# A change to a kernel

A Trainium2 kernel in raw Bass. Each change is traced through the code before it is run; then its result is given, and at the end why.

## The inputs

From the reference program:

~~~python
kernel_name = 'mk_gnn_preln_d4_gnn_r32_5a6da7'
~~~

The reference program's inputs, by name, type and shape:

~~~text
x: float32 [50000, 128]
src: int32 [25000]
dst: int32 [25000]
edge_attr_4: float32 [25000, 4]
L0_gnn_a_i: float32 [128]
L0_gnn_a_j: float32 [128]
L0_gnn_W: float32 [128, 128]
L1_gnn_agg_W: float32 [128, 128]
L1_gnn_agg_b: float32 [128]
L1_gnn_edge_W1: float32 [4, 128]
L1_gnn_edge_b1: float32 [128]
L1_gnn_edge_W2: float32 [128, 1]
L1_gnn_edge_b2: float32 [1]
L1_gnn_upd_W1: float32 [256, 128]
L1_gnn_upd_b1: float32 [128]
L1_gnn_upd_W2: float32 [128, 128]
L1_gnn_upd_b2: float32 [128]
L1_gnn_ln_g: float32 [128]
L1_gnn_ln_b: float32 [128]
L1_gnn_res_W: float32 [128, 128]
L2_gnn_W: float32 [128, 128]
L3_gnn_eps: float32 [1]
L3_gnn_W1: float32 [128, 256]
L3_gnn_b1: float32 [256]
L3_gnn_W2: float32 [256, 128]
L3_gnn_b2: float32 [128]
~~~

## The kernel

This version passes the check below. Parts that the changes do not touch are left out, as marked.

~~~python
from contextlib import ExitStack, contextmanager
import concourse.bass as bass
from concourse import mybir
F32 = mybir.dt.float32
BF16 = mybir.dt.bfloat16
I32 = mybir.dt.int32
ALU = mybir.AluOpType
ACT = mybir.ActivationFunctionType
N = 50000
E = 25000
D = 128
P = 125
ET = E // P
K = 4
EG = ET // K
NG = N // (P * K)
# ... lines 17 to 19 left out
W = 3
# ... lines 21 to 25 left out
class Steps:
    def __init__(self, eng, sem, base, passed, between=()):
        self.eng, self.sem, self.value, self.passed, self.between = eng, sem, base, passed, list(between)
    def __call__(self, ins):
        ins.then_inc(self.sem, 1)
        self.value = self.value + 1
        if self.between:
            self.between.pop(0)()
        self.eng.wait_ge(self.sem, self.value)
    def rest(self):
        for emit in self.between:
            emit()
# ... lines 38 to 47 left out
def roots(dve, step, s, last, lo, hi):
    step(last)
    dve.sem_inc(step.passed, 1)
    for k in range(lo, hi):
        last = dve.bn_aggr(s.mv[:, k, :], s.st[:, k, :])
    step(last)
    v, a, y = (x[:, lo:hi] for x in (s.v, s.a, s.y))
    step(dve.tensor_scalar(v, s.mv[:, lo:hi, 1], EPS, None, ALU.add))
    step(dve.tensor_scalar(a.bitcast(I32), v.bitcast(I32), 1, None, ALU.logical_shift_right))
    step(dve.tensor_scalar(y.bitcast(I32), a.bitcast(I32), -1.0, float(MAGIC), ALU.mult, ALU.add))
    for n in range(3):
        step(dve.scalar_tensor_tensor(a, y, -0.5, y, ALU.mult, ALU.mult))
        step(dve.tensor_tensor(a, a, v, ALU.mult))
        last = dve.scalar_tensor_tensor(y, a, 1.5, y, ALU.add, ALU.mult)
        if n < 2:
            step(last)
    return last
def minus_mean_over_root(dve, s, lo, hi):
    return dve.scalar_tensor_tensor(s.nmr[:, lo:hi], s.mv[:, lo:hi, 0], -1.0, s.y[:, lo:hi], ALU.mult, ALU.mult)
# ... lines 67 to 75 left out
def wait(eng, s, value):
    if not isinstance(value, int) or value > 0:
        eng.wait_ge(s, value)
def there(g, n):
    return not isinstance(g, int) or 0 <= g < n
def program(nc, stop, a, out):
    with ExitStack() as whole:
        bank = [whole.enter_context(nc.psum_tensor(f"bank{i}", [128, 512], F32)) for i in range(8)]
# ... lines 84 to 130 left out
        with semaphores(nc, whole, last=True) as sem:
# ... lines 132 to 137 left out
def semaphores(nc, whole, last=False):
    with ExitStack() as ctx:
# ... lines 140 to 148 left out
        with nc.Block() as block:
            def clear(eng, part):
                for s in list(known.values())[part::5]:
# ... lines 152 to 174 left out
def prepare(nc, a, sem, sb, bank, ident, dst_t, src_t, key_t, prev_t, end_t, add_t, row_t):
    with ExitStack() as ctx:
        loaded, made, step_s = sem("p_loaded"), sem("p_made"), sem("p_step")
# ... lines 178 to 180 left out
        spares = -(-ET // (W * K))
        spare = sb("spare", [P, spares * W * K], F32, ctx)
        isend = sb("isend", [P, ET], F32, ctx)
        tmp = sb("tmp", [P, ET], F32, ctx)
        with nc.Block() as block:
            @block.sync
            def _(sp):
                sp.dma_start(dst_t[:, :], a["dst_t"]).then_inc(loaded, 16)
                sp.dma_start(src_t[:, :], a["src_t"]).then_inc(loaded, 16)
                sp.dma_start(nxt_i[0:P - 1, :], a["dst_t"][1:P, :]).then_inc(loaded, 16)
                sp.dma_start(nxt_i[P - 1:P, 0:ET - 1], a["dst_t"][0:1, 1:ET]).then_inc(loaded, 16)
                sp.dma_start(nxt_i[P - 1:P, ET - 1:ET], a["dst_t"][P - 1:P, ET - 1:ET]).then_inc(loaded, 16)
                sp.dma_start(prev_i[:, 1:ET], a["dst_t"][P - 1:P, 0:ET - 1].broadcast_to([P, ET - 1])).then_inc(loaded, 16)
            @block.gpsimd
            def _(pool):
                pool.memset(ident[:, :], 0.0).then_inc(made, 1)
                pool.wait_ge(made, 1)
                pool.affine_select(out=ident[:, :], in_=ident[:, :], compare_op=ALU.not_equal, fill=1.0,
                                   base=0, pattern=[[-1, 128]], channel_multiplier=1).then_inc(made, 1)
                pool.iota(row_t[:, :], pattern=[[GC, EG], [1, K]], base=0, channel_multiplier=K)
                pool.iota(spare[:, :], pattern=[[0, spares], [P, W * K]], base=N,
                          channel_multiplier=1, allow_small_or_imprecise_dtypes=True).then_inc(made, 1)
            @block.vector
            def _(dve):
                step = Steps(dve, step_s, 0, None)
                dve.wait_ge(loaded, 96)
# ... lines 207 to 210 left out
                dve.wait_ge(made, 3)
                step(dve.tensor_scalar(tmp[:, :], prev_t[:, :], 1.0, ident[0:P, P - 1:P], ALU.add, ALU.mult))
# ... lines 213 to 215 left out
                step(dve.scalar_tensor_tensor(tmp[:, :], key_t[:, :], float(SKIP), isend[:, :], ALU.subtract, ALU.mult))
                step(dve.tensor_scalar(end_t[:, :], tmp[:, :], float(SKIP), None, ALU.add))
                step(dve.tensor_tensor(tmp[:, :], key_t[:, :], spare[:, 0:ET], ALU.subtract))
                step(dve.tensor_tensor(nxt[:, :], tmp[:, :], isend[:, :], ALU.mult))
                step(dve.tensor_tensor(add_t[:, :], nxt[:, :], spare[:, 0:ET], ALU.add))
def edge_rows(nc, a, sem, sb, bank, agg0, agg1, x3, means3, ends, h_dst, si, sj, src_p, dst_p, ew_t):
    with ExitStack() as ctx:
# ... lines 223 to 225 left out
        R = 4
# ... lines 227 to 229 left out
        ln = [Stats(t_, f"ln{b}", 2 * K) for b in range(2)]
# ... lines 231 to 237 left out
        b2 = t_("b2", [P, 1])
# ... lines 239 to 243 left out
        staged, stats, relued, dots, copied, step_s, hid_mm, hid_done, ew_mm = (
            sem("a_" + s) for s in ("staged", "stats", "relued", "dots", "copied", "step", "hid_mm", "hid_done", "ew_mm"))
# ... lines 246 to 248 left out
        with nc.Block() as block:
            @block.sync
            def _(sp):
# ... lines 252 to 259 left out
                sp.dma_start(b2[:, :], row("L1_gnn_edge_b2").broadcast_to([P, 1])).then_inc(consts, 16)
# ... lines 261 to 265 left out
                def supply(j, b, i):
                    wait(sp, hid_mm, j - 1)
# ... lines 268 to 273 left out
            def _(pool):
# ... lines 275 to 277 left out
                def gather(j, b, i):
                    wait(pool, relued, 2 * K * (j - R + 1))
# ... lines 280 to 290 left out
            def _(dve):
                dve.wait_ge(consts, 128)
                def dot(j, c):
                    def one(k, o, h, v):
                        ins = dve.scalar_tensor_tensor(junk[:, o + k, :], h, 1.0, v[:, :], ALU.mult, ALU.mult,
                                                       accum_out=sc[c][:, o + k:o + k + 1])
                        if o and k == K - 1:
                            ins.then_inc(dots, 1)
                    return ([lambda k=k: one(k, 0, h_dst[:, ds((j * K + k) * D, D)], ai) for k in range(K)]
                            + [lambda k=k: one(k, K, hs[c][:, k, :], aj) for k in range(K)])
                def scores(j, b, i, between=()):
                    c = b % 2
                    step = Steps(dve, step_s, j * STATS, passed, between)
                    dve.wait_ge(gathered[b], 128 * (i + 1))
                    for k in range(2 * K):
                        last = moments(dve, ln[c], k, xg[b][:, k, :])
                    step(roots(dve, step, ln[c], last, 0, 2 * K))
                    minus_mean_over_root(dve, ln[c], 0, 2 * K).then_inc(stats, 1)
                    step.rest()
                def group(j, b, i):
                    c = b % 2
                    dve.wait_ge(relued, 2 * K * (j + 1))
                    wait(dve, copied, j - 1)
                    if there(j + 2, EG):
                        scores(j + 2, (b + 2) % R, i + (b + 2) // R, dot(j, c))
                    else:
                        for emit in dot(j, c):
                            emit()
# ... lines 319 to 325 left out
            def _(act):
                act.wait_ge(consts, 128)
                def relu(j, b, i):
                    c = b % 2
                    act.wait_ge(stats, j + 1)
                    wait(act, dots, j - 1)
                    for k in range(2 * K):
                        o = h_dst[:, ds((j * K + k) * D, D)] if k < K else hs[c][:, k - K, :]
                        act.activation(o, xg[b][:, k, :], ACT.Relu, bias=ln[c].nmr[:, k:k + 1],
                                       scale=ln[c].rstd[:, k:k + 1]).then_inc(relued, 1)
# ... lines 336 to 339 left out
                act.activation(ew_t[:, :], bank[2][0:P, 0:ET], ACT.Sigmoid, bias=b2[:, 0:1])
# ... lines 341 to 357 left out
def softmax(nc, sem, sb, bank, ident, si, sj, dst_p, alpha, earlier, spare):
    with ExitStack() as ctx:
# ... lines 360 to 363 left out
        row = {n: t_("row_" + n, [1, 128]) for n in
               ("k0", "kl", "cont", "on", "g_on", "g_cont", "onb", "g_onb", "g_contb", "edge", "run", "enter", "rev")}
        step_s, rows_s, cols_s, e1, e2, made = (sem("s_" + n) for n in ("step", "rows", "cols", "e1", "e2", "made"))
        counts = {"step": 0, "t": 0}
        jobs = []
        with nc.Block() as block:
            @block.gpsimd
            def _(pool):
                pool.memset(earlier[:, :, :, :], 1.0).then_inc(made, 1)
                pool.wait_ge(made, 1)
# ... lines 374 to 376 left out
                last.then_inc(made, 1)
                pool.iota(spare[:, :], pattern=[[P, K]], base=N, channel_multiplier=1,
                          allow_small_or_imprecise_dtypes=True).then_inc(made, 1)
            @block.vector
            def _(dve):
                step = Steps(dve, step_s, 0, None)
# ... lines 383 to 396 left out
                step(dve.scalar_tensor_tensor(e[:, :], f[:, :], 0.01, f[:, :], ALU.mult, ALU.max))
# ... lines 398 to 400 left out
                step(dve.tensor_scalar(gate[:, :], same[:, :], 1.0, BIG, ALU.subtract, ALU.mult))
# ... lines 402 to 408 left out
                step(dve.tensor_tensor(r["on"], r["edge"], r["cont"], ALU.mult))
                step(dve.tensor_scalar(r["g_on"], r["on"], 1.0, BIG, ALU.subtract, ALU.mult))
                step(dve.tensor_scalar(r["g_cont"], r["cont"], 1.0, BIG, ALU.subtract, ALU.mult))
                step(dve.memset(r["g_contb"], -BIG))
                step(dve.tensor_copy(row["g_contb"][0:1, 0:P - 1], row["g_cont"][0:1, 1:P]))
                step(dve.tensor_scalar(r["onb"], r["edge"], 1.0, BIG, ALU.subtract, ALU.mult))
                step(dve.tensor_tensor(r["g_onb"], r["g_contb"], r["onb"], ALU.min))
                def back_max(x, res):
                    step(dve.tensor_tensor_scan(f2[:, ::-1], gate_b[:, ::-1], x[:, ::-1], -BIG, ALU.add, ALU.max))
                    to_row(row["edge"], f2[:, 0:1])
                    step(dve.tensor_tensor_scan(row["run"][0:1, P - 1::-1], row["g_onb"][0:1, P - 1::-1],
                                                row["edge"][0:1, P - 1::-1], -BIG, ALU.add, ALU.max))
                    step(dve.memset(r["enter"], -BIG))
                    step(dve.tensor_tensor(row["enter"][0:1, 0:P - 1], row["run"][0:1, 1:P], row["g_contb"][0:1, 0:P - 1], ALU.add))
                    to_col(row["enter"])
                    step(dve.tensor_tensor_scan(res[:, ::-1], gate_b[:, ::-1], x[:, ::-1], cols[:, 0:1], ALU.add, ALU.max))
                step(dve.tensor_tensor_scan(f[:, :], gate[:, :], e[:, :], -BIG, ALU.add, ALU.max))
                to_row(row["edge"], f[:, ET - 1:ET])
                step(dve.tensor_tensor_scan(r["run"], r["g_on"], r["edge"], -BIG, ALU.add, ALU.max))
                step(dve.memset(r["enter"], -BIG))
                step(dve.tensor_tensor(row["enter"][0:1, 1:P], row["run"][0:1, 0:P - 1], row["g_cont"][0:1, 1:P], ALU.add))
# ... lines 430 to 434 left out
                step(dve.tensor_tensor_scan(f[:, :], same[:, :], w[:, :], 0.0, ALU.mult, ALU.add))
                to_row(row["edge"], f[:, ET - 1:ET])
                step(dve.tensor_tensor_scan(r["run"], r["on"], r["edge"], 0.0, ALU.mult, ALU.add))
                step(dve.memset(r["enter"], 0.0))
                step(dve.tensor_tensor(row["enter"][0:1, 1:P], row["run"][0:1, 0:P - 1], row["cont"][0:1, 1:P], ALU.mult))
                to_col(row["enter"])
                step(dve.tensor_tensor_scan(f[:, :], same[:, :], w[:, :], cols[:, 0:1], ALU.mult, ALU.add))
                back_max(f, bk)
                step(dve.reciprocal(f[:, :], bk[:, :]))
                step(dve.tensor_tensor(alpha[:, :], w[:, :], f[:, :], ALU.mult))
# ... lines 445 to 449 left out
            def _(pe):
                for n, kind in enumerate(jobs):
# ... lines 452 to 456 left out
class Place:
# ... lines 458 to 462 left out
    def set(self, dve, g, b, half, t):
        wait(dve, self.placed[b % 2], 16 * self.n * half)
# ... lines 465 to 476 left out
def scatter_by_source(nc, a, sem, sb, bank, agg0, h_dst, alpha, src_p, earlier, spare, end_t, row_t, ends):
    with ExitStack() as ctx:
# ... lines 479 to 483 left out
        cnt, pick, diff = ([t_(f"{n}{b}", [P, K]) for b in range(2)] for n in ("cnt", "pick", "diff"))
# ... lines 485 to 487 left out
        keys_in = [sem(f"b_keys_in{b}") for b in range(2)]
# ... lines 489 to 493 left out
        with nc.Block() as block:
            @block.sync
            def _(sp):
                def load_keys(j, b, i):
                    wait(sp, msgs, j - 1)
                    sp.dma_start(keyrow[b][:, :], a["src_p"][ds(j * K, K), :].rearrange("(o k) p -> o (k p)", o=1)
                                 .broadcast_to([P, GC])).then_inc(keys_in[b], 16)
                over(sp, EG, 2, 1, load_keys)
            @block.gpsimd
            def _(pool):
                def scatter(j, b, i):
# ... lines 505 to 509 left out
                    wait(pool, added, 64 * j)
# ... lines 511 to 519 left out
            def _(dve):
                dve.tensor_copy(key[:, :], src_p[:, :]).then_inc(first, 1)
                dve.wait_ge(first, 1)
                def group(j, b, i):
                    place.set(dve, j, b, i, j * K)
                    step = Steps(dve, step_s, j * 4, passed)
                    wait(dve, summed, j - 1)
                    dve.wait_ge(keys_in[b], 16 * (i + 1))
                    for k in range(K):
                        t = j * K + k
                        dve.tensor_scalar(msg[b][:, k, :], h_dst[:, ds(t * D, D)], alpha[:, ds(t, 1)], None, ALU.mult)
# ... lines 531 to 533 left out
                    for k in range(K):
                        last = dve.scalar_tensor_tensor(junk[:, k, :], same[b][:, k, :], 1.0,
                                                        earlier[:, k, :, :].rearrange("p j q -> p (j q)"),
                                                        ALU.mult, ALU.mult, accum_out=cnt[b][:, k:k + 1])
                    step(last)
                    dve.tensor_scalar(pick[b][:, :], cnt[b][:, :], 0.5, None, ALU.is_lt)
                    step(dve.tensor_tensor(diff[b][:, :], key[:, ds(j * K, K)], spare[:, :], ALU.subtract))
                    step(dve.tensor_tensor(cnt[b][:, :], diff[b][:, :], pick[b][:, :], ALU.mult))
                    wait(dve, added, 64 * (j - 1))
                    dve.tensor_tensor(idx[b][:, :], cnt[b][:, :], spare[:, :], ALU.add).then_inc(indices, 1)
                over(dve, EG, 2, 1, group)
            @block.scalar
            def _(act):
                def sums_out(j, b, i):
                    act.wait_ge(summed, j + 1)
                    wait(act, added, 64 * (j - 1))
# ... lines 550 to 552 left out
            def _(pe):
                def sums(j, b, i):
                    pe.wait_ge(msgs, j + 1)
                    wait(pe, totals, j - 1)
# ... lines 557 to 562 left out
def layer0_nodes(nc, a, sem, sb, bank, ident, agg0, x1, node_rows, end_t, row_t, ends):
    with ExitStack() as ctx:
        t_ = lambda name, shape, dt=F32: sb("c_" + name, shape, dt, ctx)
        R = 6
# ... lines 567 to 574 left out
        loaded = [sem(f"c_loaded{b}") for b in range(R)]
# ... lines 576 to 581 left out
        with nc.Block() as block:
            @block.sync
            def _(sp):
                sp.dma_start(w[:, :], a["L0_gnn_W"]).then_inc(w_in, 16)
                def load(g, b):
                    sp.dma_start(ag[b][:, :, :], node_rows(agg0, g)).then_inc(loaded[b], 16)
                    sp.dma_start(x[b][:, :, :], node_rows(a["x"], g)).then_inc(loaded[b], 16)
# ... lines 589 to 599 left out
            def _(pe):
                def turn(g, b, i):
                    pe.wait_ge(loaded[b], 32 * (i + 1))
# ... lines 603 to 605 left out
                def product(g, b, i):
# ... lines 607 to 609 left out
                    wait(pe, act_done, g - 1)
# ... lines 611 to 618 left out
            def _(dve):
                dve.wait_ge(w_in, 16)
                dve.tensor_tensor(wi[:, :], w[:, :], ident[:, :], ALU.add).then_inc(w_made, 1)
                def evacuate(g, b, i):
                    dve.wait_ge(turned, g + 1)
                    wait(dve, mm, g - 1)
                    dve.tensor_copy(at[b % 2][:, :], bank[b % 2][:, 0:GC]).then_inc(turned_out, 1)
                def add_rows(g, b, i):
                    dve.wait_ge(act_done, g + 1)
                    wait(dve, stored[b], 16 * i)
                    dve.tensor_tensor(flat(z[b]), flat(y[b % 2]), flat(x[b]), ALU.add).then_inc(sums, 1)
                def group(g, b, i):
                    place.set(dve, g, b, R // 2 * i + b // 2, 2 * g + 2 - b % 2)
                    evacuate(g, b, i)
                    if there(g - 1, NG):
                        add_rows(g - 1, (b - 1) % R, i if b else i - 1)
                over(dve, NG, R, 1, group)
                add_rows(NG - 1, (NG - 1) % R, (NG - 1) // R)
            @block.scalar
            def _(act):
                def gelu(g, b, i):
                    act.wait_ge(mm, g + 1)
                    wait(act, sums, g - 1)
                    act.activation(flat(y[b % 2]), bank[2 + b % 2][0:P, 0:K * D], ACT.Gelu).then_inc(act_done, 1)
                over(act, NG, R, 1, gelu)
            @block.gpsimd
            def _(pool):
                over(pool, NG, 2, 1, lambda g, b, i: place.write(pool, g, b, passed))
                place.end(pool, NG)
def edges(nc, a, sem, sb, bank, layer, ident, x, agg, src_t, key_t, prev_t, to_t, ew_t, ends=None, ends_t=None):
    with ExitStack() as ctx:
        nm = f"e{layer}_"
        t_ = lambda name, shape, dt=F32: sb(nm + name, shape, dt, ctx)
        R = 6
        LAG = 2 if layer == 2 else 1
        AHEAD = 2 if layer == 3 else 1
        B = AHEAD + 1
        ring, three, two = range(R), range(W), range(2)
        xg = [t_(f"xg{b}", [P, K, D]) for b in ring]
        from_i = [t_(f"from_i{b}", [P, K], I32) for b in ring]
        to_i = [t_(f"to_i{b}", [P, K], I32) for b in three]
        keyrow = [t_(f"keyrow{b}", [P, GC], I32) for b in two]
        same = [t_(f"same{b}", [P, K, P]) for b in range(B)]
        carry = [t_(f"carry{b}", [P, K, P]) for b in range(B)]
        ln = [Stats(t_, f"ln{b}", 2 * K) for b in three] if layer == 3 else [Stats(t_, f"ln{b}", K) for b in two]
        msg = [t_(f"msg{b}", [P, K, D + 1]) for b in three]
        run = [t_(f"run{b}", [P, K, D + 1]) for b in range(B)]
        cnt = [t_(f"cnt{b}", [P, K]) for b in two]
        res = [t_(f"res{b}", [P, K, D]) for b in three]
        if layer == 1:
            h = [t_(f"h{b}", [P, K, D]) for b in two]
            ht = [t_(f"ht{b}", [D, GC]) for b in two]
            m = [t_(f"m{b}", [P, K, D]) for b in two]
            bias, part = t_("bias", [65, D]), t_("part", [65, D])
            split, ones = t_("split", [65, D], BF16), t_("ones", [65, P], BF16)
        if layer != 3:
            w = t_("w", [D, D])
        if layer == 2:
            rt = [t_(f"rt{b}", [D, GC]) for b in two]
        gathered = [sem(f"{nm}gathered{b}", pool=True) for b in ring]
        keys_in = [sem(f"{nm}keys_in{b}") for b in two]
        written = [sem(f"{nm}written{b}", pool=layer != 3) for b in three]
        passed = sem("passed")
        ready, from_set, to_set, step_s, stats, relued, matrices, run_mm, run_out, results = (
            sem(nm + s) for s in ("ready", "from_set", "to_set", "step", "stats", "relued", "matrices", "run_mm",
                                  "run_out", "results"))
# ... lines 685 to 689 left out
        if layer == 1:
            silued, msgs, made, made_s = (sem(nm + s) for s in ("silued", "msgs", "made", "made_s"))
# ... lines 692 to 694 left out
        with nc.Block() as block:
            @block.sync
            def _(sp):
# ... lines 698 to 702 left out
                def load_keys(j, b, i):
                    wait(sp, matrices, j - 1)
                    sp.dma_start(keyrow[b][:, :], a["dst_rows"][ds(j * K, K), :].rearrange("(o k) p -> o (k p)", o=1)
                                 .broadcast_to([P, GC])).then_inc(keys_in[b], 16)
                def store(j, b):
                    sp.wait_ge(results, j + 1)
                    sp.dma_start(agg[ds(j * GC, GC), :].rearrange("(p k) d -> p k d", k=K), res[b % W][:, :, :]).then_inc(written[b % W], 16)
# ... lines 710 to 713 left out
                if layer == 3:
# ... lines 715 to 719 left out
                    for s in three:
                        sp.wait_ge(written[s], 16 * len(range(s, EG, W)))
# ... lines 722 to 724 left out
            def _(pool):
                def gather(j, b):
                    wait(pool, relued, K * (j - R + 1))
# ... lines 728 to 734 left out
                def write(j, b):
                    pool.wait_ge(to_set, j + 1)
                    pool.sem_inc(passed, 1)
                    pool.wait_ge(results, j + 1)
                    pool.sem_inc(passed, 1)
                    for k in range(K):
                        to = bass.IndirectOffsetOnAxis(ap=to_i[b % W][:, k:k + 1], axis=0)
                        if layer == 2:
                            pool.indirect_dma_start(out=agg[:, :], out_offset=to, in_=res[b % W][:, k, :], in_offset=None,
                                                    compute_op=ALU.add).then_inc(written[b % W], 16)
                        else:
                            pool.indirect_dma_start(out=agg[:, :], out_offset=to, in_=res[b % W][:, k, :], in_offset=None,
                                                    bounds_check=N - 1, oob_is_err=False).then_inc(written[b % W], 16)
# ... lines 748 to 755 left out
                if layer != 3:
                    for j in range(EG - LAG, EG):
                        write(j, j % R)
                    for s in three:
                        pool.wait_ge(written[s], 64 * len(range(s, EG, W)))
            @block.vector
            def _(dve):
                def set_from(j, b):
                    dve.tensor_copy(from_i[b][:, :], src_t[:, ds(j * K, K)]).then_inc(from_set, 1)
                def set_to(j, b, i):
                    wait(dve, written[b % W], 64 * (2 * i + b // W))
                    dve.tensor_copy(to_i[b % W][:, :], to_t[:, ds(j * K, K)]).then_inc(to_set, 1)
                def normalize(j, b, i, between=()):
                    c = b % 2
                    step = Steps(dve, step_s, j * STATS, passed, between)
                    wait(dve, relued, K * (j - 1))
                    dve.wait_ge(gathered[b], 64 * (i + 1))
                    for k in range(K):
                        last = moments(dve, ln[c], k, xg[b][:, k, :])
                    step(roots(dve, step, ln[c], last, 0, K))
                    minus_mean_over_root(dve, ln[c], 0, K).then_inc(stats, 1)
                    step.rest()
                def pair_moments(c, i):
                    dve.wait_ge(gathered[c % R], 64 * (i + c // R + 1))
                    for k in range(K):
                        last = moments(dve, ln[(c + 1) // 2 % W], (0 if c % 2 else K) + k, xg[c % R][:, k, :])
                    return last
                def pair_roots(q, s, last, lo, hi, between):
                    step = Steps(dve, step_s, q * STATS, passed, between)
                    step(roots(dve, step, s, last, lo, hi))
                    minus_mean_over_root(dve, s, lo, hi).then_inc(stats, 1)
                    step.rest()
                def compare(j, b):
                    def one(k, matrix, keys, last):
                        t = j * K + k
                        ins = dve.tensor_scalar(matrix[b % B][:, k, :], keyrow[b % 2][:, k * P:(k + 1) * P], keys[:, ds(t, 1)], None, ALU.is_equal)
                        if last:
                            ins.then_inc(matrices, 1)
                        return ins
                    return [lambda k=k, m=m, y=y: one(k, m, y, k == K - 1 and m is carry)
                            for k in range(K) for m, y in ((same, key_t), (carry, prev_t))]
                def weigh(j, b):
                    dve.wait_ge(silued, j + 1)
# ... lines 799 to 821 stand in the diff
                    if there(j + AHEAD, EG):
                        dve.wait_ge(keys_in[(b + AHEAD) % 2], 16 * (R // 2 * i + (b + AHEAD) // 2 + 1))
# ... lines 824 to 848 stand in the diff
                    set_from(b, b)
                for msg_b in msg:
                    dve.memset(msg_b[:, :, D:D + 1], 1.0)
                for run_b in run:
                    last = dve.memset(run_b[:, :, :], 0.0)
                last.then_inc(ready, 1)
                if layer == 1:
                    dve.wait_ge(consts, n_consts)
                    bias_parts(dve, Steps(dve, made_s, 0, None), made, bias, part, split, ones)
                if layer == 3:
                    pair_roots(0, ln[0], pair_moments(0, 0), K, 2 * K, [])
                    set_from(R, 0)
                    for b in (1, 2):
                        last = pair_moments(b, 0)
                    dve.wait_ge(keys_in[0], 16)
                    dve.wait_ge(keys_in[1], 16)
                    pair_roots(1, ln[1], last, 0, 2 * K, compare(0, 0) + compare(1, 1))
                    pair_moments(3, 0)
                else:
                    normalize(0, 0, 0)
                    set_from(R, 0)
                    dve.wait_ge(keys_in[0], 16)
                    normalize(1, 1, 0, compare(0, 0))
                    normalize(2, 2, 0)
                if layer == 1:
# ... lines 874 to 881 stand in the diff
                def relu(j, c, i, k):
                    if layer == 3:
                        s, n, value = ln[(c + 1) // 2 % W], (0 if c % 2 else K) + k, R // 2 * i + (c + 1) // 2 + 1
                    else:
                        s, n, value = ln[c % 2], k, j + 1
                    if k == 0:
                        act.wait_ge(stats, value)
                    act.activation(h[c % 2][:, k, :] if layer == 1 else msg[c % W][:, k, 0:D], xg[c % R][:, k, :], ACT.Relu,
                                   bias=s.nmr[:, n:n + 1], scale=s.rstd[:, n:n + 1]).then_inc(relued, 1)
                def run_copy(j, b, k):
                    if layer == 3 and k == 0:
                        wait(act, results, j - B + 1)
                    act.wait_ge(run_mm, K * j + k + 1)
                    act.activation(run[b % B][:, k, :], run_at(k), ACT.Copy).then_inc(run_out, 1)
                def evacuate(j, b):
                    act.wait_ge(turned, j + 1)
                    if layer == 1:
                        act.activation(ht[b % 2][:, :], bank[b % 2][:, 0:GC], ACT.Copy).then_inc(turned_out, 1)
                    else:
                        act.activation(rt[b % 2][:, :], bank[6][:, 0:GC], ACT.Copy).then_inc(turned_out, 1)
# ... lines 902 to 904 left out
                def products(j, b, i):
                    wait(act, written[b % W], 64 * (2 * i + b // W))
                    act.wait_ge(mm, j + 1)
                    act.activation(flat(res[b % W]), bank[7][0:P, 0:K * D], ACT.Copy).then_inc(results, 1)
                def group(j, b, i):
                    before, b_before, i_before = j - 1, (b - 1) % R, (i if b else i - 1)
                    if layer == 2 and there(before, EG):
                        evacuate(before, b_before)
# ... lines 913 to 920 left out
                    if layer == 2 and there(before, EG):
                        products(before, b_before, i_before)
# ... lines 923 to 934 left out
            def _(pe):
# ... lines 936 to 938 left out
                if layer == 1:
                    pe.wait_ge(made, 1)
# ... lines 941 to 945 left out
                def linear(j, b, k):
                    o = bank[2 + b % 2]
                    if k == 0:
                        put_bias(pe, o, ones, split)
                        pe.wait_ge(turned_out, j + 1)
                    ins = pe.matmul(o[0:P, k * D:(k + 1) * D], ht[b % 2][:, k * P:(k + 1) * P], w[:, :],
                                    start=False, stop=(k == K - 1))
                    if k == K - 1:
                        ins.then_inc(mm, 1)
                def turn_runs(j, b):
                    pe.wait_ge(run_out, K * (j + 1))
                    for k in range(K):
                        last = pe.transpose(bank[6][:, k * P:(k + 1) * P], run[b % B][:, k, 0:D], ident[0:P, 0:P])
                    last.then_inc(turned, 1)
                def times_w(j, b, k):
                    if k == 0:
                        wait(pe, results, j)
                        pe.wait_ge(turned_out, j + 1)
                    ins = pe.matmul(bank[7][0:P, k * D:(k + 1) * D], rt[b % 2][:, k * P:(k + 1) * P], w[:, :],
                                    start=True, stop=True)
                    if k == K - 1:
                        ins.then_inc(mm, 1)
                def group(j, b, i):
# ... lines 969 to 976 left out
                    for k in range(K):
                        pe.matmul(run_at(k), same[b % B][:, k, :], msg[b % W][:, k, :], start=True, stop=False)
# ... lines 979 to 982 left out
                        before = run[b % B][:, k - 1, :] if k else run[(b - 1) % B][:, K - 1, :]
                        wait(pe, run_out, K * j + k)
                        pe.matmul(run_at(k), carry[b % B][:, k, :], before, start=False, stop=True).then_inc(run_mm, 1)
# ... lines 986 to 997 left out
def bias_parts(dve, step, made, row, part, split, ones):
    dve.memset(ones[:, :], 0.0)
    step(dve.memset(split[:, :], 0.0))
    for p in (0, 32, 64):
        dve.memset(ones[p:p + 1, :], 1.0)
    for p in (0, 32, 64):
        step(dve.tensor_copy(split[p:p + 1, :], row[p:p + 1, :]))
    for p in (32, 64):
        step(dve.tensor_tensor(part[p:p + 1, :], row[p:p + 1, :], split[p:p + 1, :], ALU.subtract))
        step(dve.tensor_copy(split[p:p + 1, :], part[p:p + 1, :]))
    step(dve.tensor_tensor(part[64:65, :], part[64:65, :], split[64:65, :], ALU.subtract))
    dve.tensor_copy(split[64:65, :], part[64:65, :]).then_inc(made, 1)
def put_bias(pe, o, ones, split):
    pe.matmul(o[0:P, 0:K * D].rearrange("p (k d) -> p k d", k=K), ones[:, :],
              split[:, :].rearrange("p (o d) -> p o d", o=1).broadcast_to([65, K, D]), start=True, stop=False)
def layer1_nodes(nc, a, sem, sb, bank, ident, x1, agg1, x2, x3, node_rows):
    with ExitStack() as ctx:
        t_ = lambda name, shape, dt=F32: sb("d_" + name, shape, dt, ctx)
        R = 10
# ... lines 1017 to 1020 left out
        b2 = t_("b2", [65, D])
        part = t_("part", [65, D])
        b2s = t_("b2s", [65, D], BF16)
        ones = t_("ones", [65, P], BF16)
# ... lines 1025 to 1031 left out
        early = [Stats(t_, f"early{b}", 2 * K) for b in two]
        ln = [Stats(t_, f"ln{b}", 2 * K) for b in two]
        loaded, stored = ([sem(f"d_{s}{b}") for b in ring] for s in ("loaded", "stored"))
        consts, b2_in, gains_in, made, made_s, first_s, step_s, normed, turned, evac, mm, silued, mo, stats, onormed, sums = (
            sem("d_" + s) for s in ("consts", "b2_in", "gains_in", "made", "made_s", "first_s", "step_s", "normed", "turned", "evac",
                                    "mm", "silued", "mo", "stats", "onormed", "sums"))
        passed = sem("passed")
        flat = lambda ap: ap.rearrange("p k d -> p (k d)")
        with nc.Block() as block:
            @block.sync
            def _(sp):
                def load(g, b):
                    sp.dma_start(x[b][:, :, :], node_rows(x1, g)).then_inc(loaded[b], 16)
                    sp.dma_start(ag[b][:, :, :], node_rows(agg1, g)).then_inc(loaded[b], 16)
# ... lines 1046 to 1054 left out
                sp.dma_start(b2[:, :], row("L1_gnn_upd_b2", 65)).then_inc(b2_in, 16)
# ... lines 1056 to 1071 left out
            def _(dve):
                def x_moments(g, b, s):
                    return [lambda k=k: moments(dve, s, k, x[b][:, k, :]) for k in range(K)]
                def group(g, b, i):
                    c = b % 2
                    lo, between = (0 if there(g + 5, NG) else K), []
                    if there(g + 6, NG):
                        dve.wait_ge(loaded[(b + 6) % R], 32 * (i + (b + 6) // R + 1))
                        between = x_moments(g + 6, (b + 6) % R, ln[1 - c])
                    step = Steps(dve, step_s, g * STATS, passed, between)
                    wait(dve, normed, g + 4 if there(g + 3, NG) else NG)
                    dve.wait_ge(mo, g + 1)
                    for k in range(K):
                        last = moments(dve, ln[c], K + k, bank[6 + c][0:P, k * D:(k + 1) * D])
                    step(roots(dve, step, ln[c], last, lo, 2 * K))
                    minus_mean_over_root(dve, ln[c], lo, 2 * K).then_inc(stats, 1)
                    step.rest()
                for g in range(4):
                    dve.wait_ge(loaded[g], 32)
                for g in range(4):
# ... lines 1092 to 1108 stand in the diff
                def normalize(g, b):
                    s, lo = (early[g // 2], g % 2 * K) if isinstance(g, int) and g < 4 else (ln[1 - b % 2], 0)
                    act.wait_ge(stats, max(g - 1, 1 + g // 2) if isinstance(g, int) else g - 1)
                    wait(act, turned, g - 1)
                    for k in range(K):
                        last = act.activation(h[b % 2][:, k, :], x[b][:, k, :], ACT.Relu,
                                              bias=s.nmr[:, lo + k:lo + k + 1], scale=s.rstd[:, lo + k:lo + k + 1])
                    last.then_inc(normed, 1)
                def evacuate(g, b):
                    c = b % 2
                    act.wait_ge(turned, g + 1)
                    act.activation(ht[b % H][:, :], bank[c][:, 0:GC], ACT.Copy)
                    act.activation(at[c][:, :], bank[2 + c][:, 0:GC], ACT.Copy).then_inc(evac, 1)
                def silu(g, b):
                    c = b % 2
                    act.wait_ge(mm, g + 1)
                    act.activation(ut[c][:, :], bank[4 + c][:, 0:GC], ACT.Silu, bias=b1[:, 0:1]).then_inc(silued, 1)
                def out_normalize(g, b):
                    c = b % 2
                    act.wait_ge(stats, g + 4)
                    wait(act, sums, 3 * (g - 1))
                    for k in range(K):
                        last = act.activation(yn[c][:, k, :], bank[6 + c][0:P, k * D:(k + 1) * D], ACT.Identity,
                                              bias=ln[c].nmr[:, K + k:K + k + 1], scale=ln[c].rstd[:, K + k:K + k + 1])
# ... lines 1133 to 1149 left out
            def _(pool):
                pool.wait_ge(gains_in, 32 * K)
                def finish(g, b, i):
                    c = b % 2
                    pool.wait_ge(onormed, g + 1)
                    pool.tensor_tensor(yn[c][:, :, :], yn[c][:, :, :], gain[:, :, :], ALU.mult).then_inc(sums, 1)
                    wait(pool, stored[b], 32 * i)
# ... lines 1157 to 1161 left out
            def _(pe):
# ... lines 1163 to 1175 left out
                def outer(g, b):
                    c = b % 2
                    o = bank[6 + c]
                    wait(pe, onormed, g - 1)
                    put_bias(pe, o, ones, b2s)
# ... lines 1181 to 1195 left out
                pe.wait_ge(made, 1)
                over(pe, NG, R, 2, group)
                outer(NG - 1, (NG - 1) % R)
def layer3_nodes(nc, a, sem, sb, bank, ident, x3, means3, ends_t, out, node_rows):
    with ExitStack() as ctx:
        t_ = lambda name, shape, dt=F32: sb("f_" + name, shape, dt, ctx)
        R, A = 12, 6
# ... lines 1203 to 1207 left out
        b2 = t_("b2", [65, D])
        part = t_("part", [65, D])
        b2s = t_("b2s", [65, D], BF16)
        ones = t_("ones", [65, P], BF16)
# ... lines 1212 to 1217 left out
        ln = [Stats(t_, f"ln{b}", 2 * K) for b in two]
        loaded = [sem(f"f_loaded{b}") for b in ring]
        stored = [sem(f"f_stored{b}") for b in short]
        gathered = [sem(f"f_gathered{b}", pool=True) for b in short]
        consts, rows_in, indices, made, made_s, step_s, stats, hs, normed, turned, rst, mm, relued2, mo, results, sums = (
            sem("f_" + s) for s in ("consts", "rows_in", "indices", "made", "made_s", "step_s", "stats", "hs", "normed",
                                    "turned", "rst", "mm", "relued2", "mo", "results", "sums"))
# ... lines 1225 to 1227 left out
        with nc.Block() as block:
            @block.sync
            def _(sp):
                def load(g, c):
                    sp.dma_start(x[c][:, :, :], node_rows(x3, g)).then_inc(loaded[c], 16)
# ... lines 1233 to 1240 left out
                sp.dma_start(b2[:, :], a["L3_gnn_b2"].rearrange("(o d) -> o d", o=1).broadcast_to([65, D])).then_inc(rows_in, 16)
# ... lines 1242 to 1251 left out
            def _(pool):
                def gather(g, b):
                    wait(pool, normed, g - A + 1)
# ... lines 1255 to 1268 left out
            def _(dve):
                def pair_moments(q, c):
                    return [lambda n=n: moments(dve, ln[c // 2 % 2], n, x[(c + n // K) % R][:, n % K, :])
                            for n in range(2 * K)]
                def wait_loaded(c, i):
                    for n in two:
                        dve.wait_ge(loaded[(c + n) % R], 16 * (i + (c + n) // R + 1))
                def set_index(g, c):
                    dve.tensor_copy(index[c % A][:, :], ends_t[:, ds(g * K, K)]).then_inc(indices, 1)
                def combine(g, c, i):
                    dve.wait_ge(hs, g + 1)
                    dve.wait_ge(gathered[c % A], 64 * (R // A * i + c // A + 1))
                    wait(dve, turned, g - 1)
                    dve.scalar_tensor_tensor(flat(rn[c % 2]), flat(h[c % 2]), eps1[:, 0:1], flat(ag[c % A]),
                                             ALU.mult, ALU.add).then_inc(normed, 1)
                    if there(g + A, NG):
                        set_index(g + A, c)
                def add_rows(g, c):
                    dve.wait_ge(results, g + 1)
                    dve.tensor_tensor(flat(z[c % A]), flat(z[c % A]), flat(x[c % R]), ALU.add).then_inc(sums, 1)
                def statistics(q, c, last, between):
                    s = ln[c // 2 % 2]
                    step = Steps(dve, step_s, q * STATS, passed, between)
                    step(roots(dve, step, s, last, 0, 2 * K))
                    minus_mean_over_root(dve, s, 0, 2 * K).then_inc(stats, 1)
                    step.rest()
                def pair(q, b, i):
                    g, c, between = 2 * q, 2 * b, []
                    for n in two:
                        if there(g - 4 + n, NG):
                            between.append(lambda n=n: add_rows(g - 4 + n, c - 4 + n))
                    if there(q + 3, NG // 2):
                        wait_loaded(c + 6, i)
                        between += pair_moments(q + 3, c + 6)[1:]
                    if there(q + 2, NG // 2):
                        statistics(q + 2, c + 4, pair_moments(q + 2, c + 4)[0](), between)
                    else:
                        for emit in between:
                            emit()
# ... lines 1308 to 1313 left out
                for emit in pair_moments(0, 0):
                    last = emit()
                statistics(0, 0, last, [])
                step = Steps(dve, made_s, 0, None)
                dve.wait_ge(rows_in, 32)
                step(dve.tensor_scalar(eps1[:, :], eps1[:, :], 1.0, None, ALU.add))
                bias_parts(dve, step, made, b2, part, b2s, ones)
                wait_loaded(2, 0)
                for emit in pair_moments(1, 2):
                    last = emit()
                wait_loaded(4, 0)
                statistics(1, 2, last, pair_moments(2, 4)[1:])
# ... lines 1326 to 1331 left out
            def _(act):
                def normalize(g, c, i):
                    s, lo = ln[c // 2 % 2], c % 2 * K
                    act.wait_ge(stats, R // 2 * i + c // 2 + 1)
                    wait(act, normed, g - 1)
# ... lines 1337 to 1340 left out
                def evacuate(g, c):
                    act.wait_ge(turned, g + 1)
                    wait(act, mm, g - 1)
                    act.activation(rt[c % 2][:, :], bank[c % 2][:, 0:GC], ACT.Copy).then_inc(rst, 1)
                def relu(g, c):
                    act.wait_ge(mm, g + 1)
                    wait(act, mo, g - 1)
                    act.activation(ut[c % 2][:, :], bank[2 + 2 * (c % 2)][:, 0:GC], ACT.Relu, bias=b1[:, 0:1])
                    act.activation(vt[c % 2][:, :], bank[3 + 2 * (c % 2)][:, 0:GC], ACT.Relu, bias=b1[:, 1:2]).then_inc(relued2, 1)
                def result(g, c, i):
                    act.wait_ge(mo, g + 1)
                    wait(act, stored[c % A], 16 * (R // A * i + c // A))
                    act.activation(flat(z[c % A]), bank[6 + c % 2][0:P, 0:K * D], ACT.Relu).then_inc(results, 1)
# ... lines 1354 to 1368 left out
            def _(pe):
# ... lines 1370 to 1374 left out
                def hidden(g, b):
                    pe.wait_ge(rst, g + 1)
                    wait(pe, relued2, g - 1)
                    pe.matmul(bank[2 + 2 * b][:, 0:GC], w1[:, 0:D], rt[b][:, :], start=True, stop=True)
                    pe.matmul(bank[3 + 2 * b][:, 0:GC], w1[:, D:2 * D], rt[b][:, :], start=True, stop=True).then_inc(mm, 1)
                def outer(g, b):
                    o = bank[6 + b]
                    wait(pe, results, g - 1)
                    put_bias(pe, o, ones, b2s)
# ... lines 1384 to 1398 left out
                pe.wait_ge(made, 1)
# ... lines 1400 to 1406 left out
def kernel(**inputs):
# ... lines 1408 to 1427 left out
    return r.results[0]["out_x"]
~~~

## The check

Each version is built for the chip and then run in the instruction-level simulator with its race detector on. The run must end, and the outputs must be finite and agree with the reference within bounds. A version can fail by a data race, a semaphore race, a deadlock, NaN or inf, wrong values, a read of memory that it has not written, or a refusal by the build. The simulator fills memory that was never written with NaN and refuses most reads of bytes that still belong to an earlier tile. The race detector takes semaphore waits and drains, with what follows from them, as order. Queue order serves between TensorE's matmuls and transposes, except in the row-tile case below; on another engine it does not order a compute instruction's write after an earlier compute instruction's read, whatever the distance. It also counts as data races, when nothing orders them, two engines on one PSUM bank and 32-partition quadrant, reads included; two matmuls from different row tiles of one tiling mode into one bank and quadrant; and two Pool instructions in which different Q7 cores both read or both write the same 16 partitions, the cores being counted from each operand's start partition. A wait on an engine's compute instruction covers its earlier compute instructions. Most reads of SBUF or PSUM bytes last written under another tensor's name are refused, padding included.

## Change 1, to the kernel above

~~~diff
--- before.py
+++ after.py
@@ -799,23 +799,16 @@
                     for k in range(K):
                         last = dve.tensor_scalar(msg[b % W][:, k, 0:D], m[b % 2][:, k, :], ew_t[:, ds(j * K + k, 1)], None, ALU.mult)
                     last.then_inc(msgs, 1)
-                def counts(j, b):
+                def means(j, b):
                     c = b % 2
                     dve.wait_ge(run_out, K * (j + 1))
                     dve.tensor_scalar(cnt[c][:, :], run[b % B][:, :, D], 1.0, None, ALU.max).then_inc(out_s, 1)
                     dve.wait_ge(out_s, 2 * j + 1)
                     dve.reciprocal(cnt[c][:, :], cnt[c][:, :]).then_inc(out_s, 1)
-                def means(j, b):
                     dve.wait_ge(out_s, 2 * j + 2)
-                    def one(k):
-                        ins = dve.tensor_scalar(res[b % W][:, k, :], run[b % B][:, k, 0:D], cnt[b % 2][:, k:k + 1], None, ALU.mult)
-                        if k == K - 1:
-                            ins.then_inc(results, 1)
-                        return ins
-                    return [lambda k=k: one(k) for k in range(K)]
-                def group_means(j, b, i):
-                    wait(dve, written[b % W], 16 * (2 * i + b // W))
-                    return means(j, b)
+                    for k in range(K):
+                        last = dve.tensor_scalar(res[b % W][:, k, :], run[b % B][:, k, 0:D], cnt[c][:, k:k + 1], None, ALU.mult)
+                    last.then_inc(results, 1)
                 def group(j, b, i):
                     if there(j + R + 1, EG):
                         set_from(j + R + 1, (b + 1) % R)
@@ -824,25 +817,24 @@
                     if layer == 2:
                         wait(dve, run_mm, K * j)
                     between = compare(j + AHEAD, b + AHEAD) if there(j + AHEAD, EG) else []
-                    if layer == 3 and there(j - 1, EG):
-                        between += group_means(j - 1, (b - 1) % R, i if b else i - 1)
                     if layer == 3:
-                        last = pair_moments(b + 4, i) if there(j + 4, EG) else between.pop(0)()
+                        last = pair_moments(b + 4, i) if there(j + 4, EG) else None
                     if layer == 3 and b % 2 == 0 and there(j + 3, EG):
+                        last = last or between.pop(0)()
                         pair_roots(R // 2 * i + (b + 4) // 2, ln[(b + 4) // 2 % W], last, 0, 2 * K if there(j + 4, EG) else K, between)
                     elif layer != 3 and there(j + 3, EG):
                         normalize(j + 3, (b + 3) % R, i + (b + 3) // R, between)
                     else:
                         for emit in between:
                             emit()
-                    if layer == 3:
-                        counts(j, b)
-                    else:
+                    if layer != 3:
                         set_to(j, b, i)
                     if layer == 1:
-                        counts(j, b)
-                        for emit in means(j, b):
-                            emit()
+                        means(j, b)
+                    if layer == 3 and there(j - 1, EG):
+                        before, i_before = (b - 1) % R, i if b else i - 1
+                        wait(dve, written[before % W], 16 * (2 * i_before + before // W))
+                        means(j - 1, before)
                     if layer == 1 and there(j + 1, EG):
                         weigh(j + 1, (b + 1) % R)
                 for b in ring:
@@ -874,8 +866,8 @@
                     weigh(0, 0)
                 over(dve, EG, R, R, group)
                 if layer == 3:
-                    for emit in group_means(EG - 1, (EG - 1) % R, (EG - 1) // R):
-                        emit()
+                    dve.wait_ge(written[(EG - 1) % W], 16 * ((EG - 1) // W))
+                    means(EG - 1, (EG - 1) % R)
             @block.scalar
             def _(act):
                 act.wait_ge(ready, 1)
@@ -1092,17 +1084,18 @@
                     for k in range(K):
                         last = moments(dve, early[g // 2], g % 2 * K + k, x[g][:, k, :])
                 fifth, sixth = x_moments(4, 4, ln[1]), x_moments(5, 5, ln[0])
-                for n, (s, between) in enumerate(((early[0], []), (early[1], fifth[:-1] + sixth[:-1]), (ln[1], []))):
+                def first_stats(n, s, blocks, last, between):
                     step = Steps(dve, first_s, n * STATS, passed, between)
-                    step(roots(dve, step, s, last, 0, s.n if n < 2 else K))
-                    minus_mean_over_root(dve, s, 0, s.n if n < 2 else K).then_inc(stats, 1)
+                    step(roots(dve, step, s, last, 0, blocks))
+                    minus_mean_over_root(dve, s, 0, blocks).then_inc(stats, 1)
                     step.rest()
-                    if n == 0:
-                        dve.wait_ge(b2_in, 16)
-                        bias_parts(dve, Steps(dve, made_s, 0, None), made, b2, part, b2s, ones)
-                        for g in (4, 5):
-                            dve.wait_ge(loaded[g], 32)
-                    last = (fifth[-1], sixth[-1], lambda: None)[n]()
+                first_stats(0, early[0], 2 * K, last, [])
+                dve.wait_ge(b2_in, 16)
+                bias_parts(dve, Steps(dve, made_s, 0, None), made, b2, part, b2s, ones)
+                for g in (4, 5):
+                    dve.wait_ge(loaded[g], 32)
+                first_stats(1, early[1], 2 * K, fifth[0](), fifth[1:] + sixth[:-1])
+                first_stats(2, ln[1], K, sixth[-1](), [])
                 over(dve, NG, R, 6, group)
             @block.scalar
             def _(act):
~~~

### Trace

1. The diff, in order.
 - Hunk 1: in `edges`, `counts` and the deferred `means` become one `means(j, b)`, touching `run`, `cnt`, `res`, `out_s`, `results`. `group_means` goes.
 - Hunk 2: in `group`, layer 3 no longer runs `counts(j, b)` at its end. It runs `means(j - 1, before)` there instead. `between` holds only compares, and `last` may be None before `last or between.pop(0)()`.
 - Hunk 3: the tail does `wait_ge(written[...])` and then `means(EG - 1, ...)`.
 - Hunk 4: in `layer1_nodes` the first-statistics loop becomes `first_stats`, with the fifth group's moments issued in a different order.

2. Constants. ET = 25000/125 = 200, K = 4, EG = 50, R = 6, W = 3. In layer 3, AHEAD = 2 and B = 3. In layer 1, AHEAD = 1 and B = 2.

3. Inside `means`: the max increments `out_s` to 2j+1, then a wait. The reciprocal takes it to 2j+2, then a wait, then four scalings with `results` on the last. Per group that is two `out_s` increments and one `results`, as before. The DRAIN does not make a same-engine read-after-write safe, but here semaphores stand between the steps. `cnt[c]` is rewritten two groups later. The `out_s` waits of the group between cover the earlier reads of `cnt`. Counts and hazards agree.

4. `written` values. j = 6, b = 0, i = 1: before = 5, i_before = 0, so the value is 16*(0+1) = 16 on slot 2, whose earlier store is group 2. j = 7: before = 0, i_before = 1, value 32 on slot 0, groups 0 and 3. Tail: slot 49 % 3 = 1, value 16*16 = 256, groups 1, 4, ..., 46, sixteen stores. `res` is protected.

5. Does the lag deadlock with `run_copy`? ACT waits `results >= j - 2` before writing `run[b % 3]` for group j. DVE in its group j waits `run_out >= 4j`, the copies of group j-1. Those need `results >= j - 3`, so means(j-4), run in DVE group j-3. Matrices for j-1 were made in DVE group j-3 as well, and statistics run ahead. The slot of `run` for group j holds group j-3, whose means are complete at that value. No cycle appears.

6. Removed waits. The old `counts(j, b)` at the end of group j held `dve.wait_ge(run_out, K * (j + 1))`. After it, when group j+1 began, DVE knew that all runs of group j had been copied out. `run_copy` itself waits `run_mm >= K*j + k + 1`, so it also knew that the matmuls of group j had completed. What relied on that knowledge?

7. `compare(j + AHEAD, b + AHEAD)` in DVE group j writes `same[(b+2) % 3]` and `carry[(b+2) % 3]`. That is the slot of group j-1. PE group j-1 reads it in `pe.matmul(run_at(k), same[b % B]...)` and `carry[b % B]...`. The write needs `run_mm >= 4j`, or `run_out >= 4j`. The explicit wait is `if layer == 2: wait(dve, run_mm, K * j)`, which excludes layer 3. Before the change, counts(j-1) supplied `run_out >= 4j`. Now the last such wait before the compares is means(j-2) in group j-1, which gives only `run_out >= 4(j-1)`. The `means(j-1)` that would give 4j stands after the compares.

8. Concrete first trips. Prologue: compares 0 and 1 fill slots 0 and 1. j = 0: compare(2) fills fresh slot 2, and `there(-1)` is false, so no means and no `run_out` wait. j = 1: compare(3) writes slot 0. DVE has waited on no `run_out` or `run_mm` at all, while PE group 0 reads `same[0]` and `carry[0]`.
   The other waits on the way at j = 1:
   - `keys_in[1] >= 32`: load_keys(3) waits `matrices >= 2`, which DVE's own compares raise. Nothing from PE.
   - `gathered[5] >= 64`: gather(5) waits `relued` at K*0, so nothing.
   - `pair_roots` steps are DVE's own semaphore, and at odd b they are absent.
   So none of these closes it.

9. Middle trip, j = 20: compare(22) writes slot 1, and group 19 used slot 1. `gathered` for group 24 follows from `relued >= 4*19`, groups up to 18. ReLU comes before a group's matmuls, so this does not show group 19's matmuls complete. `keys_in` for 22 follows `matrices >= 21`; the matrices come from DVE. Any store on SP follows `results`, raised by DVE's means up to 18, so `run_out >= 76`, not 80. Four matmul pairs of group 19 stay unordered with the writes. The ACT and PE group bodies are partly left out, but a wait on those engines reaches DVE only through the semaphores named.

10. Does layer 1 suffer the same? B = 2 and compare(j+1) writes the slot of j-1. `means(j-1)` ran at the end of group j-1 with `run_out >= 4j`. Ordered. Layer 2 has its explicit `run_mm` wait.

11. Late layer-3 trips. j = 45: moments of group 49. j = 46: `last` is None, so the first compare of 48 becomes `last`. It is not the one that carries `matrices`, and seven remain in `between`. Roots cover 0..K for group 49, and `step(last)` covers its earlier moments. j = 47 emits the compares of 49 directly. j = 48 and 49 have none and only do means. Sound apart from step 7.

12. Hunk 4. `fifth[0]()` serves as `last`. The remaining 3 + 3 moments go in `between` or `rest`. `sixth[-1]` is then stepped before the roots of `ln[1]` over K blocks, and its wait covers the fifth group's moments. Block counts 2K, 2K, K match `s.n` and K, and the `first_s` bases n*STATS are unchanged. The `b2_in` and `loaded` waits still precede their readers.

13. Weighing. One fault stands: in layer 3, DVE's compares overwrite `same` and `carry` slots that TensorE may still be reading for group j-1, first at j = 1 against group 0. It depends on no rare schedule for the detector, since no semaphore path exists in the printed code. If timing favours PE, the values would come out right, and the data race would still be reported. Forecast: a data race.

Verdict before the run: it fails with a data race (chance of passing: 6 in 100).

### Result

The version failed with a data race.

~~~text
RaceCondition: Single-core race (core 0)
WRITE(e3_same0) without proper synchronization with prior op READ(e3_same0) which is PE instruction #5411, but this WRITE is only synchronized with PE instructions through #5410.
Prior Instruction I-16593 :  PE Matmult wait:S[e3_relued]>=4 out=[dt.float32@bank4_set:[[512, 125], [1, 129]]] in=[dt.float32@e3_msg0_set:[[516, 125], [1, 129]], dt.float32@e3_same0_set:[[500, 125], [1, 125]]] start_tensor_calc=True stop_tensor_calc=False tile_size=(128, 128) tile_position=(0, 0) 
Current Instruction I-15074 : DVE TensorScalarPtr out=[dt.float32@e3_same0_set:[[500, 125], [1, 125]]] in=[dt.int32@e3_keyrow1_set:[[500, 125], [1, 125]], dt.float32@key_t_set+12:[[200, 125], [1, 1]]] op0=AluOpType.is_equal reverse0=False op1=AluOpType.bypass reverse1=False apply_transpose=False is_tensor_scalar_addr=False is_scalar_tensor_tensor=False is_tensor_tensor_scan=False negate_second_output=False 
~~~

## Trying a fix

Step 8 found this. The DVE write to e3_same0 reads key_t_set+12, column 3*K, and e3_keyrow1: `compare(3)` at j = 1. PE #5411, behind e3_relued >= 4, is group 0's first matmul; the write is ordered only through #5410.

~~~diff
--- before.py
+++ after.py
@@ -815,5 +815,5 @@
                     if there(j + AHEAD, EG):
                         dve.wait_ge(keys_in[(b + AHEAD) % 2], 16 * (R // 2 * i + (b + AHEAD) // 2 + 1))
-                    if layer == 2:
+                    if layer != 1:
                         wait(dve, run_mm, K * j)
                     between = compare(j + AHEAD, b + AHEAD) if there(j + AHEAD, EG) else []
~~~

At `run_mm >= K * j` the last carry matmul of group j-1 is complete, and TensorE's earlier matmuls with it, so both slots are free before the compares. A deadlock is the new risk, but group j-1 needs matrices from DVE group j-3 and `results >= j - 3`, also given there. The old `counts(j - 1, ...)` waited for more at that point. `means` keeps its own `run_out` wait. Left-out ACT and PE lines leave a small doubt. Chance of passing: 93 in 100.

The patched version passed the check.

The run confirms that `run_mm >= K * j` orders the compares after group j-1's matmuls, and that no deadlock follows. The patch cures the fault and keeps the deferred `means`; on a chip it was not run. The wait stands before more than the compares: `pair_moments(b + 4, i)`, which touches neither slot, now stands behind that wait too, and groups 48 and 49 wait with no compare left to protect. No run tested `first_stats` alone.

## Why change 1 failed

The rule is the detector's: a DVE write over bytes that TensorE reads earlier must be ordered after that read by semaphore waits or drains, with what follows from them. Before the change, `counts(j, b)` closed group j with `dve.wait_ge(run_out, K * (j + 1))`, ahead of the next group's compares.

On a chip the engines run in parallel, and the Trainium skill calls unsynchronised access to the same memory a real hazard; a late TensorE would multiply by another group's matrix (not run).

The trace in hindsight. Steps 6 to 8 decided the case and hold: the lost wait, the slots of j+2 and j-1 that agree modulo 3, and the first pair at j = 1. Recounted, `keys_in[1] >= 32`, `gathered[5] >= 64`, the 76 against 80 of step 9, and the `written` values 16, 32 and 256 all hold. Step 9 leaned partly on left-out ACT and PE bodies and said so; the first result settles that no hidden wait protects group 0's read. That result did not test the deadlock argument of step 5. The patched version keeps the deferred `means` and `first_stats` and passed, so both hold under the check.

To carry over. When a block holding a cross-engine wait moves later in a software-pipelined loop, recount for every buffer written ahead of the new position which group's reads the remaining waits cover, against prefetch distance and ring depth.
